# A change to a kernel

A Trainium2 kernel in raw Bass. Each change is traced through the code before it is run; then its result is given, and at the end why.

## The inputs

From the reference program:

~~~python
kernel_name = 'mk_xattn_ffn_d1_seqx_r8_50bb1d'
~~~

The reference program's inputs, by name, type and shape:

~~~text
x: float32 [64, 64, 256]
ctx_2048: float32 [64, 64, 256]
L0_xattn_q_w: float32 [256, 256]
L0_xattn_q_b: float32 [256]
L0_xattn_k_w: float32 [256, 256]
L0_xattn_k_b: float32 [256]
L0_xattn_v_w: float32 [256, 256]
L0_xattn_v_b: float32 [256]
L0_xattn_k_img_w: float32 [256, 256]
L0_xattn_k_img_b: float32 [256]
L0_xattn_v_img_w: float32 [256, 256]
L0_xattn_v_img_b: float32 [256]
L0_xattn_o_w: float32 [256, 256]
L0_xattn_o_b: float32 [256]
L0_xattn_norm_q_w: float32 [256]
L0_xattn_norm_k_w: float32 [256]
L0_xattn_norm_k_img_w: float32 [256]
L0_ffn_gate_w: float32 [8, 256]
L0_ffn_w1: float32 [8, 352, 256]
L0_ffn_w2: float32 [8, 256, 176]
~~~

## The kernel

This version passes the check below. Parts that the changes do not touch are left out, as marked.

~~~python
from contextlib import ExitStack
import numpy as np
import concourse.bass as bass
from concourse import mybir
ALU = mybir.AluOpType
ACT = mybir.ActivationFunctionType
AX = mybir.AxisListType
F32 = mybir.dt.float32
F32R = mybir.dt.float32r
F16 = mybir.dt.float16
BF16 = mybir.dt.bfloat16
I32 = mybir.dt.int32
U32 = mybir.dt.uint32
P = 128
B, L, D = 64, 64, 256
NH, HD = 16, 16
NE, FI = 8, 176
KC = D // P
NB = P // L
T = B * L
NT = T // P
NPAIR = NH // 2
NQ = NPAIR // KC
# ... lines 24 to 29 stand in the diff
ROW = D + 2
# ... lines 31 to 35 left out
FA, FB = P, FI - P
# ... lines 37 to 43 stand in the diff
        self.slot = s % SKEW
        self.par = s % 2
        self.quad = j + s // SKEW
        self.pair = j * 2 + s // 2
        self.live = not isinstance(j, int) or 0 <= self.n < NT
        self.twins = j * 2 + s // 2
def need(eng, sem, value):
    if isinstance(value, int) and value <= 0:
        return
    eng.wait_ge(sem, value)
def need_alone(eng, passed, sem, value):
# ... lines 55 to 67 stand in the diff
    def sem(name):
        return stack.enter_context(nc.semaphore(name))
    bank = stack.enter_context(nc.psum_tensor("bank", [P, 8, 512], F32))
    ident = sb("ident", [P, P], F32)
# ... lines 72 to 79 left out
    one_neg = sb("one_neg", [P, 2], F32)
# ... lines 81 to 90 stand in the diff
    we_l = sb("we_l", [P, NE * EW], F32R)
    x1 = sb("x1", [P, NT, D], F32)
# ... lines 93 to 100 stand in the diff
    xt_l = sb("xt_l", [P, 2, KC, P], F32R)
    ct_h = sb("ct_h", [P, 2, KC, P], F32R)
    ct_l = sb("ct_l", [P, 2, KC, P], F32R)
    square = sb("square", [P, 2, D], BF16)
    sumsq = sb("sumsq", [P, 2, 2], F32)
    ms_eps = sb("ms_eps", [P, 2, 2], F32)
    r_qk = sb("r_qk", [P, 2, 2], F32)
# ... lines 108 to 112 left out
    qn = late[:, 0:D]
# ... lines 114 to 120 left out
    wp_f = probs[:, :, :].rearrange("p a b -> p (a b)")
    r_sum = sb("r_sum", [P, 2, NH], F32)
    att = sb("att", [P, 2, NH, HD], F32)
    at_h = sb("at_h", [P, 2, KC, P], F32R)
    at_l = sb("at_l", [P, 2, KC, P], F32R)
# ... lines 126 to 134 stand in the diff
    top_no = sb("top_no", [P, 2, 2], F32)
    gap = sb("gap", [P, 2, 2], F32)
    e_gap = sb("e_gap", [P, 2, 2], F32)
# ... lines 138 to 144 stand in the diff
    place_f = sb("place_f", [P, 2, 2], F32)
# ... lines 146 to 149 left out
    tables = square[0:1, :, :].rearrange("p a d -> p (a d)").bitcast(I32)
# ... lines 151 to 156 stand in the diff
    hst_h, hst_l, au_h, au_l = xt_h, xt_l, at_h, at_l
# ... lines 158 to 167 left out
    cum = cum.rearrange("p (a e) -> p a e", a=2)
# ... lines 169 to 175 stand in the diff
        return kp[:, t.par, part].rearrange("p b c q l -> p (c q) b l")
    def q_part(dst, t, g):
        return dst[g * 2 * HD:(g + 1) * 2 * HD, t.par, :, :, g, :].rearrange("p b c l -> p c b l")
    def q_bank(g):
        return kq_bank[g * 2 * HD:(g + 1) * 2 * HD, 0:D].rearrange("p (c b l) -> p c b l", c=KC, b=NB)
# ... lines 181 to 186 stand in the diff
    row_sent = [sem(f"row_sent{s}") for s in range(SKEW)]
    pads_sent = sem("pads_sent")
    sp_passed, pool_passed, dve_passed, pe_passed = (sem(n) for n in ("sp_passed", "pool_passed", "dve_passed", "pe_passed"))
    pool_setup = sem("pool_setup")
    dve_setup = sem("dve_setup")
# ... lines 192 to 205 stand in the diff
    y_sent = [sem(f"y_sent{r}") for r in range(4)]
    names2 = """h2_transposed h2_h_ready h2_l_ready gate_up silu_ready act_ready act_transposed
        au_h_ready au_l_ready y_done y_ready""".split()
    F = {n: sem(n) for n in names2}
    fin_loaded = [sem(f"fin_loaded{g}") for g in range(NT // 2)]
# ... lines 211 to 218 stand in the diff
    mo_bank = bank[:, 7, :]
# ... lines 220 to 227 stand in the diff
        for e in range(first, NE, 2):
            at = eng.value_load(pad_at[0:1, e:e + 1], min_val=0, max_val=NE * REG)
            eng.dma_start(sorted_rows[bass.ds(at, P), :], pad_rows[:, :]).then_inc(pads_sent, 16)
    @block.sync
# ... lines 232 to 237 stand in the diff
        sp.dma_start(wp_f[:, WQK:2 * WQK], w_proj[:, WQK:2 * WQK]).then_inc(w_loaded[1], 16)
# ... lines 239 to 248 stand in the diff
        def load_weights(t):
            need_alone(sp, sp_passed, S["we_ready"], t.n - 1)
            sp.dma_start(we_f[:, t.par, :], w_exp[bass.ds(t.n * P, P), :]).then_inc(we_loaded[t.par], 16)
# ... lines 252 to 285 left out
        for r, at in enumerate(first_rows):
# ... lines 287 to 299 left out
    def _(pool):
        done = [0]
        def setup(ins):
            done[0] += 1
            ins.then_inc(pool_setup, 1)
        def after():
# ... lines 306 to 312 stand in the diff
        def weights_lo(t):
            need_alone(pool, pool_passed, S["we_h_ready"], t.n + 1)
            cols = bass.ds(t.n * WS, WS)
            pool.tensor_tensor(we_l[:, cols], we_f[:, t.par, :], we_h[:, cols].bitcast(F32),
                               ALU.subtract).then_inc(S["we_ready"], 1)
        def inv_sqrt(t, out_, tmp, in_, scale, eps, ready, mid, done_):
            need_alone(pool, pool_passed, ready, t.n + 1)
            pool.tensor_scalar(tmp, in_, scale, eps, ALU.mult, ALU.add).then_inc(mid, 1)
            need_alone(pool, pool_passed, mid, t.n + 1)
# ... lines 322 to 331 stand in the diff
            need_alone(pool, pool_passed, S["kn_ready"], t.n - 1)
            need_alone(pool, pool_passed, S["q_squared"], t.n + 1)
            inv_sqrt(t, r_qk[:, t.par, :], ms_eps[:, t.par, :], sumsq[:, t.par, :], 1.0 / D, 1e-6,
# ... lines 335 to 344 stand in the diff
            need_alone(pool, pool_passed, R["weight_set1"], a.pair + 1)
            pool.tensor_tensor(w[:, 0, :], one_e[:, :], one_neg[:, :], ALU.pow).then_inc(R["weight_set2"], 1)
            need_alone(pool, pool_passed, R["weight_set2"], a.pair + 1)
            pool.tensor_tensor(w[:, 1, :], e_gap[:, pp, :], w[:, 0, :], ALU.mult).then_inc(R["weight_set3"], 1)
        def send(t):
            need_alone(pool, pool_passed, S["row2_ready"], t.n + 1)
            pool.tensor_copy(row[:, :, t.slot, D:D + 1].bitcast(I32), result_row[:, :, bass.ds(t.n, 1)]
                             ).then_inc(S["ids_set"], 1)
            need_alone(pool, pool_passed, S["ids_set"], t.n + 1)
            need_alone(pool, pool_passed, R["place_set"], t.pair + 1)
            need_alone(pool, pool_passed, R["weight_set3"], t.pair + 1)
            for k in range(2):
                pool.indirect_dma_start(
                    sorted_rows, bass.IndirectOffsetOnAxis(ap=place_i[:, t.slot // 2, k, t.par:t.par + 1], axis=0),
                    row[:, k, t.slot, :], None, bounds_check=ROWS - 1, oob_is_err=False
                ).then_inc(row_sent[t.slot], 16)
        def turn(j, s):
            if Tile(j, s + 1).live:
                ctx_lo(Tile(j, s + 1))
            if Tile(j, s + 2).live:
# ... lines 365 to 374 stand in the diff
                weights_lo(Tile(j, s))
        setup(pool.memset(ident[:, :], 0.0))
# ... lines 377 to 381 left out
        setup(pool.affine_select(out=ident[:, :], in_=ident[:, :], compare_op=ALU.not_equal, fill=1.0,
                                 base=0, pattern=[[-1, P]], channel_multiplier=1))
# ... lines 384 to 389 left out
        setup(pool.affine_select(out=below[:, :], in_=below[:, :], compare_op=ALU.is_ge, fill=1.0,
                                 base=0, pattern=[[-1, P]], channel_multiplier=1))
        setup(pool.affine_select(out=upto[:, :, :], in_=upto[:, :, :], compare_op=ALU.is_ge, fill=0.0,
                                 base=0, pattern=[[1, NE], [-1, NE]], channel_multiplier=0))
# ... lines 394 to 429 left out
    def _(act):
# ... lines 431 to 435 left out
        def ln1_norm(t):
# ... lines 437 to 443 stand in the diff
            act.copy(k_parts(t, 0), kq_bank.rearrange("p (x b l) -> p x b l", b=NB, l=L)
                     ).then_inc(S["k_h_ready"], 1)
        def q_hi(t):
# ... lines 447 to 449 left out
            need(act, S["scored"], t.n - 1)
            for g in range(NQ):
# ... lines 452 to 458 stand in the diff
            act.wait_ge(we_loaded[t.par], (t.twins + 1) * 16)
            act.copy(we_h[:, bass.ds(t.n * WS, WS)], we_f[:, t.par, :]).then_inc(S["we_h_ready"], 1)
        def row_copy(t):
            act.wait_ge(S["row_ready"], t.n + 1)
# ... lines 463 to 470 left out
        def k_square(t):
# ... lines 472 to 502 stand in the diff
            act.activation(probs[:, t.par, :], score_bank, ACT.Exp).then_inc(S["probs_ready"], 1)
        def k_scale(t):
            act.wait_ge(S["qk_rstd"], t.n + 1)
# ... lines 506 to 529 stand in the diff
                static = isinstance(j, int)
                t.twins_ok = not static or t.n >= 2
                t.quads_ok = not static or t.n >= 4
                t.at = t.n if static else bass.ds(t.n, 1)
                return t
# ... lines 535 to 556 left out
            if tile(0).live:
                weights_hi(tile(0))
# ... lines 559 to 588 stand in the diff
        split_hi(1)
# ... lines 590 to 628 left out
    def _(dve):
        done = [0]
        def setup(ins):
            done[0] += 1
# ... lines 633 to 640 stand in the diff
        setup(dve.memset(neg_max[:, :, :].rearrange("p u n -> p (u n)").bitcast(F32), 0.0))
        setup(dve.memset(v_sb[:, :, :, :, :], 1.0))
        setup(dve.memset(v_bd[:, :, :, :, :], 0.0))
# ... lines 644 to 655 stand in the diff
            after()
            dve.wait_ge(bias_parts_ready, 2)
# ... lines 658 to 709 left out
        def att_lo(t):
            dve.wait_ge(S["at_h_ready"], t.n + 1)
            need(dve, S["o_projected"], t.n - 1)
            dve.tensor_tensor(at_l[:, t.par, :, :], av_bank[:, 0:D].rearrange("p (c n) -> p c n", c=KC),
# ... lines 714 to 725 stand in the diff
            need_alone(dve, dve_passed, S["ln2_stats"], t.n + 1)
            dve.bn_aggr(mean_var2[:, t.par, :], stats2[:, t.par, :]).then_inc(S["ln2_mean"], 1)
        def ln2_norm(t):
# ... lines 729 to 735 stand in the diff
                dve.wait_ge(pool_setup, SETUP_POOL)
            need_alone(dve, dve_passed, S["logit_ready"], b.n + 1)
            for m in range(2):
                dve.max(top8[:, m, :], logit[:, m, :]).then_inc(R["tops"], 1)
# ... lines 740 to 742 left out
            dve.tensor_tensor(gap[:, pp, :], top8[:, :, 1], top8[:, :, 0], ALU.subtract).then_inc(R["gap_ready"], 1)
            dve.wait_ge(R["no_ready"], a.pair * 3 + 2)
            dve.tensor_copy(top_no[:, :, :], top8_no[:, :, 0:2]).then_inc(R["no_ready"], 1)
            dve.wait_ge(R["no_ready"], a.pair * 3 + 3)
            for k in range(2):
                dve.tensor_tensor(chosen[:, pp, k, :, :], expert_no[:, :].unsqueeze(1).to_broadcast([P, 2, NE]),
                                  top_no[:, :, k:k + 1].to_broadcast([P, 2, NE]), ALU.is_equal
                                  ).then_inc(R["choice_ready"], 1)
            dve.wait_ge(R["choice_ready"], a.pair * 3 + 2)
# ... lines 752 to 758 stand in the diff
            dve.wait_ge(R["place_ready"], a.pair + 1)
            dve.tensor_tensor(filled[:, :], filled[:, :], counts[:, 2 * NE:3 * NE], ALU.add
                              ).then_inc(R["filled_new"], 1)
            dve.tensor_tensor(place_of[:, :, :, :], chosen[:, pp, :, :, :],
                              place[:, :, :].unsqueeze(1).to_broadcast([P, 2, 2, NE]), ALU.mult
                              ).then_inc(R["place_sel"], 1)
            dve.wait_ge(R["place_sel"], a.pair + 1)
            dve.tensor_reduce(place_f[:, :, :], place_of[:, :, :, :], AX.X, ALU.add).then_inc(R["place_sum"], 1)
            dve.wait_ge(R["place_sum"], a.pair + 1)
            if a.sent is not None:
                dve.wait_ge(row_sent[a.slot], a.sent)
                dve.wait_ge(row_sent[b.slot], a.sent)
            dve.tensor_copy(place_i[:, pp, :, :], place_f[:, :, :]).then_inc(R["place_set"], 1)
        def turn(j, s):
            def tile(lag):
                t = Tile(j, s - lag)
                static = isinstance(j, int)
                t.twins_ok = not static or t.n >= 2
                t.quads_ok = not static or t.n >= 4
                t.at = t.n if static else bass.ds(t.n, 1)
                t.sent = t.quad * 32 if t.quads_ok else None
                return t
# ... lines 781 to 800 left out
            if ahead:
# ... lines 802 to 829 stand in the diff
# ... lines 830 to 902 left out
    def _(pe):
        pe.wait_ge(pool_setup, SETUP_POOL_FIRST)
        QM, KM, VM, OM = range(4)
        def three(dst, a_h, a_l, b_h, b_l, start, stop):
# ... lines 907 to 920 stand in the diff
        def tr_k(t):
            pe.wait_ge(S["kn_ready"], t.n + 1)
# ... lines 923 to 934 left out
        def score_max(t):
# ... lines 936 to 946 left out
            ins.then_inc(S["max_scored"], 1)
        def weigh(t):
# ... lines 949 to 955 stand in the diff
                    ins = pe.matmul(av_bank[b * L:(b + 1) * L, g * 2 * VW:(g + 1) * 2 * VW],
# ... lines 957 to 976 stand in the diff
            pe.transpose(mo_bank[:, 0:P // 2].bitcast(BF16), neg_max[:, t.par, :], ident_b[:, :]
                         ).then_inc(S["neg_max_transposed"], 1)
        def tr_att(t):
            pe.wait_ge(S["att_ready"], t.n + 1)
            for c in range(KC):
# ... lines 982 to 993 stand in the diff
            pe.wait_ge(S["q_l_ready"], NQ * t.n + NQ)
            pe.wait_ge(S["max_found"], t.n + 1)
            for b in range(NB):
                for c in range(KC):
# ... lines 998 to 1003 left out
                    for gh in range(NQ // 2):
# ... lines 1005 to 1034 stand in the diff
            pe.matmul(c[:, 2 * NE:3 * NE], ones_b[:, :], a, start=True, stop=False)
            pe.matmul(c[:, 2 * NE:3 * NE], ones_b[:, :], b, start=False, stop=True).then_inc(R["routed"], 1)
        def turn(j, s):
            static = isinstance(j, int)
            i = j * SKEW + s
            def tile(lag):
                return Tile(j, s - lag)
            def seen(value):
                return min(value, NT) if static else value
# ... lines 1044 to 1054 left out
                tr_q(tile(1))
# ... lines 1056 to 1087 stand in the diff
            for c in range(KC):
                ins = pe.transpose(bank[:, p, c * P:(c + 1) * P], hs[:, r, c * P:(c + 1) * P], ident[:, :])
            ins.then_inc(F["h2_transposed"], 1)
# ... lines 1091 to 1102 left out
        def down(m, p, w, last):
# ... lines 1104 to 1106 left out
            for n in range(2):
                w_h, w_l = (t[:, 2 * KC * FI + n * D:][:, bass.ds(w, D)] for t in (we_h, we_l))
                ins = three(bank[:, 6 + p, 0:D], au_h[:, p, n, :], au_l[:, p, n, :], w_h, w_l, n == 0, n == 1)
# ... lines 1110 to 1116 stand in the diff
            i = j * RING + r
# ... lines 1118 to 1131 left out
    first, last = 2, NT // SKEW - 1
# ... lines 1133 to 1148 left out
def kernel(**inputs):
    import concourse.bacc as bacc
    from concourse.bass_utils import run_bass_kernel_spmd
    def get(name):
        return np.ascontiguousarray(inputs[name])
# ... lines 1154 to 1157 left out
    w_proj = np.stack([weight("L0_xattn_q_w"), weight("L0_xattn_k_img_w"), w_v, weight("L0_xattn_o_w")], 1)
    bias = np.concatenate([get("L0_xattn_q_b"), get("L0_xattn_k_img_b"), get("L0_xattn_v_img_b")[v_order],
                           get("L0_xattn_o_b")])
# ... lines 1161 to 1163 left out
    w2b[:FB] = w2[FA:]
# ... lines 1165 to 1174 stand in the diff
        "norm_q": get("L0_xattn_norm_q_w"),
# ... lines 1176 to 1185 left out
~~~

## The check

Each version is built for the chip and then run in the instruction-level simulator with its race detector on. The run must end, and the outputs must be finite and agree with the reference within bounds. A version can fail by a data race, a semaphore race, a deadlock, NaN or inf, wrong values, a read of memory that it has not written, or a refusal by the build. The simulator fills memory that was never written with NaN and refuses most reads of bytes that still belong to an earlier tile.

## Change 1, to the kernel above

~~~diff
--- before.py
+++ after.py
@@ -24,6 +24,7 @@
 KX = D + HD
 VW = HD + 1
 IMG_LEN = 257
+DG = D + NE
 assert L <= IMG_LEN
 REG = T + P
 ROWS = NE * REG + P
@@ -37,7 +38,7 @@
 WS = NE * EW // NT
 assert WS * NT == NE * EW
 SKEW = 4
-LAST = NT + 7
+LAST = NT + 6
 class Tile:
     def __init__(self, j, s):
         self.n = j * SKEW + s
@@ -55,13 +56,13 @@
     need(eng, sem, value)
     if not isinstance(value, int):
         eng.sem_inc(passed, 1)
-def build(nc, x, ctx_t, w_proj, w_exp, w_gate, bias, norm_q, norm_k, out):
+def build(nc, x, ctx_t, w_proj, w_out, w_exp, w_gate, bias, norm_q, norm_k, out):
     sorted_rows = nc.dram_tensor("sorted_rows", (ROWS, ROW), F32, kind="Internal").ap()
     expert_out = nc.dram_tensor("expert_out", (2 * T, D), F32, kind="Internal").ap()
     with ExitStack() as stack:
-        build_in(nc, stack, x, ctx_t, w_proj, w_exp, w_gate, bias, norm_q, norm_k, out,
+        build_in(nc, stack, x, ctx_t, w_proj, w_out, w_exp, w_gate, bias, norm_q, norm_k, out,
                  sorted_rows, expert_out)
-def build_in(nc, stack, x, ctx_t, w_proj, w_exp, w_gate, bias, norm_q, norm_k, out,
+def build_in(nc, stack, x, ctx_t, w_proj, w_out, w_exp, w_gate, bias, norm_q, norm_k, out,
              sorted_rows, expert_out):
     def sb(name, shape, dt):
         return stack.enter_context(nc.sbuf_tensor(name, shape, dt))
@@ -81,10 +82,14 @@
     zero_one = sb("zero_one", [2, 2], F32)
     ones_row_f = sb("ones_row_f", [P, P], F32)
     ones_row = sb("ones_row", [P, P], F32R)
-    bias_hl = sb("bias_hl", [P, 4 * D], F32R)
-    wp_h = sb("wp_h", [P, 4, KC, D], F32R)
-    wp_l = sb("wp_l", [P, 4, KC, D], F32R)
-    gate_w = sb("gate_w", [P, KC, NE], F32)
+    bias_hl = sb("bias_hl", [P, 4, DG], F32R)
+    wp_h = sb("wp_h", [P, 4, KC, DG], F32R)
+    wp_l = sb("wp_l", [P, 4, KC, DG], F32R)
+    gate_in = sb("gate_in", [P, KC * NE + KC], F32)
+    gate_c = sb("gate_c", [P, KC, NE], F32)
+    gate_b = sb("gate_b", [P, KC, NE], F32)
+    gate_o = sb("gate_o", [2, NE], F32)
+    x_gate = sb("x_gate", [P, SKEW, NE], F32)
     qk_norm = sb("qk_norm", [P, D], F32)
     we_f = sb("we_f", [P, 2, WS], F32)
     we_h = sb("we_h", [P, NE * EW], F32R)
@@ -93,8 +98,8 @@
     ctx_in = sb("ctx_in", [P, 2, KC * P], F32)
     stats = sb("stats", [P, 2, 6], F32)
     mean_var = sb("mean_var", [P, 2, 2], F32)
-    veps = sb("veps", [P, 2, 1], F32)
-    rstd = sb("rstd", [P, 2, 1], F32)
+    veps = sb("veps", [P, SKEW, 1], F32)
+    rstd = sb("rstd", [P, SKEW, 1], F32)
     shift = sb("shift", [P, 2, 1], F32)
     xn = sb("xn", [P, 2, D], F32)
     xt_h = sb("xt_h", [P, 2, KC, P], F32R)
@@ -126,9 +131,8 @@
     stats2 = sb("stats2", [P, 2, 6], F32)
     mean_var2 = sb("mean_var2", [P, 2, 2], F32)
     veps2 = sb("veps2", [P, 2, 1], F32)
-    rstd2 = sb("rstd2", [P, 2, 1], F32)
+    rstd2 = sb("rstd2", [P, SKEW, 1], F32)
     row = sb("row", [P, 2, SKEW, ROW], F32)
-    ht = sb("ht", [P, 2, KC, P], F32)
     logit = sb("logit", [P, 2, NE], F32)
     top8 = sb("top8", [P, 2, 8], F32)
     top8_no = sb("top8_no", [P, 2, 8], U32)
@@ -138,7 +142,6 @@
     one_e = sb("one_e", [P, 2], F32)
     chosen = sb("chosen", [P, 2, 2, 2, NE], F32)
     chosen_b = sb("chosen_b", [P, 2, 2, NE], BF16)
-    counts = sb("counts", [P, 3 * NE], F32)
     filled = sb("filled", [P, NE], F32)
     place = sb("place", [P, 2, NE], F32)
     place_of = sb("place_of", [P, 2, 2, NE], F32)
@@ -151,6 +154,9 @@
     slot_row, slot_w = tables[:, 0:NSLOT], tables[:, NSLOT:2 * NSLOT]
     k_norm = row[:, 1, 0, 0:D]
     bias_f = row[0:2, 0, :, 0:D]
+    wo_in = row[:, 1, 2:4, 0:D]
+    gate_w = gate_in[:, 0:KC * NE].rearrange("p (c e) -> p c e", c=KC)
+    o_bias = gate_in[:, KC * NE:KC * NE + KC]
     def words(t, pattern):
         return t.rearrange(pattern)
     hs = late[:, 0:RING * ROW].rearrange("p (r d) -> p r d", r=RING)
@@ -169,7 +175,9 @@
     tiles_i, count_i, pad_at = tiles_i.bitcast(I32), count_i.bitcast(I32), pad_at.bitcast(I32)
     fin_in = [we[:, n * 4 * D:(n + 1) * 4 * D].bitcast(F32).rearrange("p (k m d) -> p k m d", k=2, m=2)
               for we in (we_h, we_l) for n in range(NT // 4)]
-    count_cols = slice(P, P + 3 * NE)
+    gate_cols = slice(D, DG)
+    count_cols = slice(320, 320 + 3 * NE)
+    mean_cols, fold_cols, o_cols = slice(352, 352 + NE), slice(368, 368 + KC * NE), slice(392, 392 + NE)
     def flat(t):
         return t.rearrange("p q l -> p (q l)")
     def k_parts(t, part):
@@ -181,6 +189,7 @@
     x_first, x_second, x_third, x_rest = sem("x_first"), sem("x_second"), sem("x_third"), sem("x_rest")
     w_loaded = [sem("w_qk_loaded"), sem("w_vo_loaded")]
     bias_loaded, norms_loaded, gate_w_loaded = sem("bias_loaded"), sem("norms_loaded"), sem("gate_w_loaded")
+    wo_loaded = sem("wo_loaded")
     ctx_loaded = [sem(f"ctx_loaded{p}") for p in range(2)]
     we_loaded = [sem(f"we_loaded{p}") for p in range(2)]
     v_spread = [sem(f"v_spread{p}") for p in range(2)]
@@ -192,14 +201,16 @@
     bias_cleared = sem("bias_cleared")
     q_cleared = sem("q_cleared")
     w_hi_ready, bias_parts_ready = sem("w_hi_ready"), sem("bias_parts_ready")
+    mean_ready, gate_centred = sem("mean_ready"), sem("gate_centred")
+    fold_ready, gate_done = sem("fold_ready"), sem("gate_done")
     names = """ln1_stats ln1_mean ln1_veps ln1_rstd ln1_shift xn_ready x_transposed xt_h_ready xt_l_ready
         ct_h_ready ct_ready k_projected projected v_ready q_squared k_squared qk_veps qk_rstd qn_ready kn_ready
         k_transposed k_h_ready k_l_ready q_transposed q_h_ready q_l_ready max_scored max_found neg_hi_ready neg_max_ready
         neg_max_transposed neg_max_t_ready scored probs_ready weighed sum_inverted att_ready
         att_transposed at_h_ready at_l_ready o_projected x1_ready ln2_stats ln2_mean ln2_veps
-        ln2_rstd row_ready row2_ready h_transposed ht_ready gated logit_ready we_h_ready we_ready ids_set""".split()
+        ln2_rstd row_ready row2_ready x_gate_ready logit_ready we_h_ready we_ready ids_set""".split()
     S = {n: sem(n) for n in names}
-    pair_names = "tops no_ready gap_ready choice_ready e_gap_ready routed counts_ready place_ready filled_new place_sel place_sum place_set weight_set1 weight_set2 weight_set3".split()
+    pair_names = "tops no_ready gap_ready choice_ready e_gap_ready routed place_ready filled_new place_sel place_sum place_set weight_set1 weight_set2 weight_set3".split()
     R = {n: sem(n) for n in pair_names}
     plan = sem("plan")
     hs_loaded = [sem(f"hs_loaded{r}") for r in range(RING)]
@@ -211,8 +222,8 @@
     fin_stored = sem("fin_stored")
     fin_sum1, fin_sum2 = sem("fin_sum1"), sem("fin_sum2")
     tr_bank = bank[:, 0, :]
-    qv_bank = bank[:, 1, :]
-    k_bank = bank[:, 2, :]
+    qp_bank = bank[:, 1, :]
+    kv_bank = bank[:, 2, :]
     kq_bank = bank[:, 3, :]
     score_bank = bank[:, 4:6, :].rearrange("p a b -> p (a b)")
     av_bank = bank[:, 6, :]
@@ -220,8 +231,9 @@
     block = stack.enter_context(nc.Block())
     SETUP_POOL = 21
     SETUP_POOL_FIRST = 6
-    SETUP_DVE = 12
-    SETUP_DVE_QK = 10
+    SETUP_DVE = 15
+    SETUP_DVE_QK = 13
+    SETUP_DVE_ONES = 8
     WQK = 2 * KC * D
     def send_pads(eng, first):
         eng.wait_ge(plan, 1)
@@ -232,6 +244,7 @@
     def _(sp):
         x_v = x.rearrange("(t p) d -> p t d", p=P)
         sp.dma_start(x1[:, 0:2, :], x_v[:, 0:2, :]).then_inc(x_first, 16)
+        sp.dma_start(gate_in[:, :], w_gate).then_inc(gate_w_loaded, 16)
         sp.dma_start(wp_f[:, 0:WQK], w_proj[:, 0:WQK]).then_inc(w_loaded[0], 16)
         sp.dma_start(ctx_in[:, 0, :], ctx_t[0:P, :]).then_inc(ctx_loaded[0], 16)
         sp.dma_start(bias_f, bias.rearrange("r (m d) -> r m d", m=4)).then_inc(bias_loaded, 16)
@@ -239,10 +252,10 @@
         sp.dma_start(qk_norm[:, :], norm_q.partition_broadcast(P)).then_inc(norms_loaded, 16)
         sp.dma_start(k_norm, norm_k.partition_broadcast(P)).then_inc(norms_loaded, 16)
         sp.dma_start(ctx_in[:, 1, :], ctx_t[P:2 * P, :]).then_inc(ctx_loaded[1], 16)
+        sp.dma_start(wo_in, w_out.rearrange("p (c d) -> p c d", c=KC)).then_inc(wo_loaded, 16)
         sp.dma_start(we_f[:, 0, :], w_exp[0:P, :]).then_inc(we_loaded[0], 16)
         sp.dma_start(x1[:, 2:8, :], x_v[:, 2:8, :]).then_inc(x_second, 16)
         sp.dma_start(we_f[:, 1, :], w_exp[P:2 * P, :]).then_inc(we_loaded[1], 16)
-        sp.dma_start(gate_w[:, :, :], w_gate.rearrange("p (c e) -> p c e", c=KC)).then_inc(gate_w_loaded, 16)
         def load_ctx(t):
             need_alone(sp, sp_passed, S["ct_ready"], t.n - 1)
             sp.dma_start(ctx_in[:, t.par, :], ctx_t[bass.ds(t.n * P, P), :]).then_inc(ctx_loaded[t.par], 16)
@@ -306,7 +319,7 @@
             pool.wait_ge(pool_setup, done[0])
         def ctx_lo(t):
             need_alone(pool, pool_passed, S["ct_h_ready"], t.n + 1)
-            need_alone(pool, pool_passed, S["projected"], t.n - 1)
+            need_alone(pool, pool_passed, S["k_projected"], t.n - 1)
             src = ctx_in[:, t.par, :].rearrange("p (c n) -> p c n", c=KC)
             pool.tensor_tensor(ct_l[:, t.par, :, :], src, ct_h[:, t.par, :, :].bitcast(F32),
                                ALU.subtract).then_inc(S["ct_ready"], 1)
@@ -322,10 +335,10 @@
             pool.tensor_tensor(out_, tmp, half_neg[:, 0:tmp.shape[1]], ALU.pow).then_inc(done_, 1)
         def ln1(t):
             need_alone(pool, pool_passed, S["xn_ready"], t.n - 1)
-            inv_sqrt(t, rstd[:, t.par, :], veps[:, t.par, :], mean_var[:, t.par, 1:2], 1.0, 1e-5,
+            inv_sqrt(t, rstd[:, t.slot, :], veps[:, t.slot, :], mean_var[:, t.par, 1:2], 1.0, 1e-5,
                      S["ln1_mean"], S["ln1_veps"], S["ln1_rstd"])
             need_alone(pool, pool_passed, S["ln1_rstd"], t.n + 1)
-            pool.tensor_scalar(shift[:, t.par, :], mean_var[:, t.par, 0:1], rstd[:, t.par, :], -1.0, ALU.mult, ALU.mult
+            pool.tensor_scalar(shift[:, t.par, :], mean_var[:, t.par, 0:1], rstd[:, t.slot, :], -1.0, ALU.mult, ALU.mult
                                ).then_inc(S["ln1_shift"], 1)
         def qk_rms(t):
             need_alone(pool, pool_passed, S["qn_ready"], t.n - 1)
@@ -335,10 +348,10 @@
                      S["k_squared"], S["qk_veps"], S["qk_rstd"])
         def ln2(t):
             need_alone(pool, pool_passed, S["row_ready"], t.n - 1)
-            inv_sqrt(t, rstd2[:, t.par, :], veps2[:, t.par, :], mean_var2[:, t.par, 1:2], 1.0, 1e-5,
+            inv_sqrt(t, rstd2[:, t.slot, :], veps2[:, t.par, :], mean_var2[:, t.par, 1:2], 1.0, 1e-5,
                      S["ln2_mean"], S["ln2_veps"], S["ln2_rstd"])
         def weights(a, b, pp):
-            need_alone(pool, pool_passed, R["e_gap_ready"], a.pair + 1)
+            need_alone(pool, pool_passed, R["e_gap_ready"], (a.pair + 1) * 2)
             need_alone(pool, pool_passed, S["row2_ready"], b.n + 1)
             w = row[:, :, a.slot:a.slot + 2, D + 1:D + 2].rearrange("p k m d -> p k (m d)")
             pool.tensor_scalar(one_e[:, :], e_gap[:, pp, :], 1.0, 1.0, ALU.mult, ALU.add).then_inc(R["weight_set1"], 1)
@@ -365,10 +378,10 @@
                 ln1(Tile(j, s + 2))
             if Tile(j, s).live:
                 qk_rms(Tile(j, s))
-            if s % 2 == 1 and Tile(j, s - 7).live:
-                weights(Tile(j, s - 7), Tile(j, s - 6), (s - 7) // 2 % 2)
-            if Tile(j, s - 7).live:
-                send(Tile(j, s - 7))
+            if s % 2 == 0 and Tile(j, s - 6).live:
+                weights(Tile(j, s - 6), Tile(j, s - 5), (s - 6) // 2 % 2)
+            if Tile(j, s - 6).live:
+                send(Tile(j, s - 6))
             if Tile(j, s - 3).live:
                 ln2(Tile(j, s - 3))
             if Tile(j, s).live:
@@ -437,7 +450,7 @@
             act.wait_ge(S["ln1_shift"], t.n + 1)
             need(act, S["x_transposed"], t.n - 1)
             act.activation(xn[:, t.par, :], x1[:, t.at, :], ACT.Identity, bias=shift[:, t.par, :],
-                           scale=rstd[:, t.par, :]).then_inc(S["xn_ready"], 1)
+                           scale=rstd[:, t.slot, :]).then_inc(S["xn_ready"], 1)
         def k_hi(t):
             act.wait_ge(S["k_transposed"], t.n + 1)
             need(act, S["scored"], t.n - 1)
@@ -452,7 +465,7 @@
                 act.copy(q_part(qp_h, t, g), q_bank(g)).then_inc(S["q_h_ready"], 1)
         def ctx_hi(t):
             act.wait_ge(ctx_loaded[t.par], (t.twins + 1) * 16)
-            need(act, S["projected"], t.n - 1)
+            need(act, S["k_projected"], t.n - 1)
             act.copy(ct_h[:, t.par, :, :], ctx_in[:, t.par, :].rearrange("p (c n) -> p c n", c=KC)
                      ).then_inc(S["ct_h_ready"], 1)
         def weights_hi(t):
@@ -472,31 +485,27 @@
             act.wait_ge(S["k_projected"], t.n + 1)
             need(act, S["k_squared"], t.n)
             need(act, S["qk_veps"], t.n - 1)
-            act.activation(square[:, 1, :], k_bank[:, 0:D], ACT.Square,
+            act.activation(square[:, 1, :], kv_bank[:, 0:D], ACT.Square,
                            accum_out=sumsq[:, t.par, 1:2]).then_inc(S["k_squared"], 1)
         def q_square(t):
             act.wait_ge(S["projected"], t.n + 1)
             need(act, S["q_squared"], t.n)
-            act.activation(square[:, 0, :], qv_bank[:, 0:D], ACT.Square,
+            act.activation(square[:, 0, :], qp_bank[:, 0:D], ACT.Square,
                            accum_out=sumsq[:, t.par, 0:1]).then_inc(S["q_squared"], 1)
         def v_copy(t):
+            act.wait_ge(S["k_projected"], t.n + 1)
             if t.twins_ok:
                 act.wait_ge(v_spread[t.par], t.twins * 64)
             else:
                 act.wait_ge(dve_setup, SETUP_DVE)
             act.copy(v_sb[:, t.par, :, :, 0:HD],
-                     qv_bank[:, D:2 * D].rearrange("p (q g d) -> p q g d", q=2, g=NPAIR)
+                     kv_bank[:, D:2 * D].rearrange("p (q g d) -> p q g d", q=2, g=NPAIR)
                      ).then_inc(S["v_ready"], 1)
         def att_hi(t):
             act.wait_ge(S["att_transposed"], t.n + 1)
             need(act, S["o_projected"], t.n - 1)
             act.copy(at_h[:, t.par, :, :], av_bank[:, 0:D].rearrange("p (c n) -> p c n", c=KC)
                      ).then_inc(S["at_h_ready"], 1)
-        def ht_copy(t):
-            act.wait_ge(S["h_transposed"], t.n + 1)
-            need(act, S["gated"], t.n - 1)
-            act.copy(ht[:, t.par, :, :], tr_bank[:, 0:D].rearrange("p (c n) -> p c n", c=KC)
-                     ).then_inc(S["ht_ready"], 1)
         def softmax_exp(t):
             act.wait_ge(S["scored"], t.n + 1)
             need(act, S["weighed"], t.n - 1)
@@ -506,24 +515,14 @@
             need(act, S["k_transposed"], t.n - 1)
             dst = kn[:, t.par, :].rearrange("p (q x) -> p q x", q=2)[:, :, 0:D].rearrange(
                 "p q (g r d) -> p q g r d", g=NPAIR, r=2)[:, :, :, 0, :]
-            act.activation(dst, k_bank[:, 0:D].rearrange("p (g q d) -> p q g d", g=NPAIR, q=2), ACT.Copy,
+            act.activation(dst, kv_bank[:, 0:D].rearrange("p (g q d) -> p q g d", g=NPAIR, q=2), ACT.Copy,
                            scale=r_qk[:, t.par, 1:2]).then_inc(S["kn_ready"], 1)
-        def logits_copy(t):
-            act.wait_ge(S["gated"], t.n + 1)
-            if t.choice is not None:
-                act.wait_ge(R["no_ready"], t.choice)
-            act.copy(logit[:, t.par, :], av_bank[:, 0:NE]).then_inc(S["logit_ready"], 1)
-        def counts_copy(pair, used, gated):
-            act.wait_ge(R["routed"], pair + 1)
-            if gated is not None:
-                act.wait_ge(S["gated"], gated)
-            if used:
-                act.wait_ge(R["filled_new"], pair)
-                act.wait_ge(R["place_ready"], pair)
-            act.copy(counts[:, :], av_bank[:, count_cols]).then_inc(R["counts_ready"], 1)
-        def gap_exp(pair, pp):
-            act.wait_ge(R["gap_ready"], pair + 1)
-            act.activation(e_gap[:, pp, :], gap[:, pp, :], ACT.Exp).then_inc(R["e_gap_ready"], 1)
+        def gap_exp(a, b, pp):
+            act.wait_ge(R["gap_ready"], a.pair + 1)
+            act.wait_ge(S["ln2_rstd"], b.n + 1)
+            for m, t in enumerate((a, b)):
+                act.activation(e_gap[:, pp, m:m + 1], gap[:, pp, m:m + 1], ACT.Exp, scale=rstd2[:, t.slot, :]
+                               ).then_inc(R["e_gap_ready"], 1)
         def turn(j, s):
             def tile(lag):
                 t = Tile(j, s - lag)
@@ -559,30 +558,21 @@
                 k_scale(tile(0))
             if tile(4).live:
                 row_copy(tile(4))
-            if tile(4).live:
-                ht_copy(tile(4))
             if tile(2).live:
                 softmax_exp(tile(2))
-            if s % 2 == 0 and tile(6).live:
-                counts_copy(tile(6).pair, not isinstance(j, int) or tile(6).n >= 2,
-                            tile(4).n + 1 if tile(4).live else None)
-                gap_exp(tile(6).pair, (s - 6) // 2 % 2)
-            if tile(4).live:
-                t = tile(4)
-                before = (j * 2 + (s - 6) // 2 + 1) * 3
-                t.choice = before if not isinstance(j, int) or t.n >= 2 else None
-                logits_copy(t)
+            if s % 2 == 1 and tile(5).live:
+                gap_exp(tile(5), tile(4), (s - 5) // 2 % 2)
         def split_hi(n):
             act.wait_ge(w_loaded[n], 16)
-            act.copy(wp_h[:, 2 * n:2 * n + 2, :, :].rearrange("p m c n -> p (m c n)"), wp_f[:, n * WQK:(n + 1) * WQK]
-                     ).then_inc(w_hi_ready, 1)
+            act.copy(wp_h[:, 2 * n:2 * n + 2, :, 0:D], wp_f[:, n * WQK:(n + 1) * WQK].rearrange(
+                "p (m c n) -> p m c n", m=2, c=KC)).then_inc(w_hi_ready, 1)
         t = Tile(0, 0)
         t.at = 0
         split_hi(0)
         ctx_hi(t)
         act.wait_ge(bias_loaded, 16)
         act.wait_ge(bias_cleared, 1)
-        act.copy(bias_hl[0:2, :].rearrange("r (m d) -> r m d", m=4), bias_f).then_inc(bias_parts_ready, 1)
+        act.copy(bias_hl[0:2, :, 0:D], bias_f).then_inc(bias_parts_ready, 1)
         act.wait_ge(pool_setup, SETUP_POOL_FIRST)
         act.activation(bias_f, bias_f, ACT.Copy, scale=zero_one[:, 1:2]).then_inc(bias_parts_ready, 1)
         ln1_norm(t)
@@ -633,8 +623,8 @@
             ins.then_inc(dve_setup, 1)
         def after():
             dve.wait_ge(dve_setup, done[0])
-        bias_h4 = bias_hl[0:2, :].rearrange("r (m d) -> r m d", m=4)
-        dve.memset(bias_hl[:, :].bitcast(F32), 0.0).then_inc(bias_cleared, 1)
+        bias_h4 = bias_hl[0:2, :, 0:D]
+        dve.memset(bias_hl[:, :, :].bitcast(F32), 0.0).then_inc(bias_cleared, 1)
         setup(dve.memset(ones_row_f[:, :], 0.0))
         after()
         setup(dve.memset(ones_row_f[0:2, :], 1.0))
@@ -644,12 +634,39 @@
         setup(dve.memset(late[:, D:D + 4 * KX], 0.0))
         after()
         setup(dve.tensor_copy(ones_row[:, :], ones_row_f[:, :]))
+        after()
+        setup(dve.memset(ones_row_f[:, :], 1.0 / D))
+        def centre_gate():
+            dve.wait_ge(gate_w_loaded, 16)
+            dve.wait_ge(mean_ready, 1)
+            dve.tensor_tensor(gate_c[:, :, :], gate_w, mo_bank[:, mean_cols].unsqueeze(1).to_broadcast([P, KC, NE]),
+                              ALU.subtract).then_inc(gate_centred, 1)
+            dve.wait_ge(gate_centred, 1)
+            for c in range(KC):
+                dve.tensor_scalar(gate_b[:, c, :], gate_c[:, c, :], o_bias[:, c:c + 1], float(D), ALU.mult, ALU.mult
+                                  ).then_inc(gate_centred, 1)
+            split_gate(0, gate_c[:, :, :])
+        def split_gate(m, w):
+            setup(dve.tensor_copy(wp_h[:, m, :, gate_cols], w))
+            after()
+            setup(dve.tensor_tensor(wp_l[:, m, :, gate_cols], w, wp_h[:, m, :, gate_cols].bitcast(F32), ALU.subtract))
+        def fold_gate():
+            dve.wait_ge(fold_ready, 1)
+            o_gate, o_hl = mo_bank[0:2, o_cols], bias_hl[0:2, 3, gate_cols]
+            dve.tensor_scalar(gate_o[:, :], o_gate, zero_one[:, 1:2], None, ALU.mult).then_inc(gate_done, 1)
+            dve.tensor_copy(o_hl, o_gate).then_inc(gate_done, 1)
+            fold = mo_bank[:, fold_cols].rearrange("p (c e) -> p c e", c=KC)
+            dve.tensor_copy(wp_h[:, 3, :, gate_cols], fold).then_inc(gate_done, 1)
+            dve.wait_ge(gate_done, 3)
+            dve.scalar_tensor_tensor(o_hl, o_hl.bitcast(F32), zero_one[:, 0:1], gate_o[:, :], ALU.mult, ALU.add
+                                     ).then_inc(gate_done, 1)
+            dve.tensor_tensor(wp_l[:, 3, :, gate_cols], fold, wp_h[:, 3, :, gate_cols].bitcast(F32), ALU.subtract
+                              ).then_inc(gate_done, 1)
         def split_lo(n):
             dve.wait_ge(w_hi_ready, n + 1)
-            setup(dve.tensor_tensor(wp_l[:, 2 * n:2 * n + 2, :, :].rearrange("p m c n -> p (m c n)"),
-                                    wp_f[:, n * WQK:(n + 1) * WQK],
-                                    wp_h[:, 2 * n:2 * n + 2, :, :].rearrange("p m c n -> p (m c n)").bitcast(F32),
-                                    ALU.subtract))
+            setup(dve.tensor_tensor(wp_l[:, 2 * n:2 * n + 2, :, 0:D],
+                                    wp_f[:, n * WQK:(n + 1) * WQK].rearrange("p (m c n) -> p m c n", m=2, c=KC),
+                                    wp_h[:, 2 * n:2 * n + 2, :, 0:D].bitcast(F32), ALU.subtract))
         def split_biases():
             dve.wait_ge(pool_setup, SETUP_POOL_FIRST)
             setup(dve.tensor_scalar(zero_one[:, 0:1], zero_one[:, 1:2], -2.0, 1.0, ALU.mult, ALU.add))
@@ -714,12 +731,17 @@
                               at_h[:, t.par, :, :].bitcast(F32), ALU.subtract).then_inc(S["at_l_ready"], 1)
         def q_scale(t):
             dve.wait_ge(S["qk_rstd"], t.n + 1)
-            dve.wait_ge(S["v_ready"], t.n + 1)
             need(dve, S["q_transposed"], t.n)
-            dve.scalar_tensor_tensor(qn, qv_bank[:, 0:D], r_qk[:, t.par, 0:1], qk_norm[:, :], ALU.mult, ALU.mult).then_inc(S["qn_ready"], 1)
+            dve.scalar_tensor_tensor(qn, qp_bank[:, 0:D], r_qk[:, t.par, 0:1], qk_norm[:, :], ALU.mult, ALU.mult).then_inc(S["qn_ready"], 1)
+        def gate_of_x(t):
+            dve.wait_ge(S["projected"], t.n + 1)
+            dve.tensor_scalar(x_gate[:, t.slot, :], qp_bank[:, gate_cols], veps[:, t.slot, :], rstd[:, t.slot, :],
+                              ALU.mult, ALU.mult).then_inc(S["x_gate_ready"], 1)
         def residual(t):
             dve.wait_ge(S["o_projected"], t.n + 1)
             dve.tensor_tensor(x1[:, t.at, :], mo_bank[:, 0:D], x1[:, t.at, :], ALU.add).then_inc(S["x1_ready"], 1)
+            dve.tensor_tensor(logit[:, t.par, :], mo_bank[:, gate_cols], x_gate[:, t.slot, :], ALU.add
+                              ).then_inc(S["logit_ready"], 1)
             need_alone(dve, dve_passed, S["x1_ready"], t.n + 1)
             dve.bn_stats(stats2[:, t.par, :], x1[:, t.at, :]).then_inc(S["ln2_stats"], 1)
             need(dve, S["row_ready"], t.n - 1)
@@ -729,7 +751,7 @@
             dve.wait_ge(S["ln2_rstd"], t.n + 1)
             if t.quads_ok:
                 dve.wait_ge(row_sent[t.slot], t.quad * 32)
-            dve.tensor_scalar(row[:, 0, t.slot, 0:D], x1[:, t.at, :], mean_var2[:, t.par, 0:1], rstd2[:, t.par, :],
+            dve.tensor_scalar(row[:, 0, t.slot, 0:D], x1[:, t.at, :], mean_var2[:, t.par, 0:1], rstd2[:, t.slot, :],
                               ALU.subtract, ALU.mult).then_inc(S["row_ready"], 1)
         def choose(a, b, pp):
             if a.first:
@@ -752,7 +774,8 @@
             dve.tensor_tensor(chosen_b[:, pp, :, :], chosen[:, pp, 0, :, :], chosen[:, pp, 1, :, :], ALU.add
                               ).then_inc(R["choice_ready"], 1)
         def route(a, b, pp):
-            dve.wait_ge(R["counts_ready"], a.pair + 1)
+            dve.wait_ge(R["routed"], a.pair + 1)
+            counts = mo_bank[:, count_cols]
             dve.tensor_tensor(place[:, :, :], counts[:, 0:2 * NE].rearrange("p (m e) -> p m e", m=2),
                               filled[:, :].unsqueeze(1).to_broadcast([P, 2, NE]), ALU.add
                               ).then_inc(R["place_ready"], 1)
@@ -802,28 +825,29 @@
                 ln1_mean(ahead)
             if tile(1).live:
                 q_lo(tile(1))
-            routed_first = s % 2 == 1 and tile(7).live and isinstance(j, int) and not tile(3).live
-            if routed_first:
-                route(tile(7), tile(6), (s - 7) // 2 % 2)
             if tile(4).live:
                 ln2_norm(tile(4))
             if tile(3).live:
                 att_lo(tile(3))
-            if s % 2 == 0 and tile(6).live:
-                a = tile(6)
-                a.first = isinstance(j, int) and a.n == 0
-                choose(a, tile(5), (s - 6) // 2 % 2)
-            if s % 2 == 1 and tile(7).live and not routed_first:
-                route(tile(7), tile(6), (s - 7) // 2 % 2)
+            if s % 2 == 1 and tile(5).live:
+                route(tile(5), tile(4), (s - 5) // 2 % 2)
+            if isinstance(j, int) and j == s == 0:
+                fold_gate()
             if tile(0).live:
+                gate_of_x(tile(0))
                 q_scale(tile(0))
             if tile(3).live:
                 residual(tile(3))
+            if s % 2 == 0 and tile(4).live:
+                a = tile(4)
+                a.first = isinstance(j, int) and a.n == 0
+                choose(a, tile(3), (s - 4) // 2 % 2)
         for n in range(2):
             t = Tile(0, n)
             t.at = n
             ln1_stats(t, x_first)
             ln1_mean(t)
+        centre_gate()
         split_lo(0)
         split_biases()
         assert done[0] == SETUP_DVE_QK, done[0]
@@ -907,14 +931,13 @@
             pe.matmul(dst, a_h, b_h, start=start, stop=False)
             pe.matmul(dst, a_h, b_l, start=False, stop=False)
             return pe.matmul(dst, a_l, b_h, start=False, stop=stop)
-        def project(dst, a_h, a_l, m):
+        def project(dst, a_h, a_l, m, cols):
             for c in range(KC):
-                three(dst, a_h[:, c, :], a_l[:, c, :], wp_h[:, m, c, :], wp_l[:, m, c, :], c == 0, False)
-            return pe.matmul(dst, ones_row[:, :], bias_hl[:, m * D:(m + 1) * D], start=False, stop=True)
+                three(dst, a_h[:, c, :], a_l[:, c, :], wp_h[:, m, c, 0:cols], wp_l[:, m, c, 0:cols], c == 0, False)
+            return pe.matmul(dst, ones_row[:, :], bias_hl[:, m, 0:cols], start=False, stop=True)
         def tr_x(t):
             pe.wait_ge(S["xn_ready"], t.n + 1)
             need(pe, S["xt_l_ready"], t.n)
-            need(pe, S["ht_ready"], t.n - 4)
             for c in range(KC):
                 ins = pe.transpose(tr_bank[:, c * P:(c + 1) * P], xn[:, t.par, c * P:(c + 1) * P], ident[:, :])
             ins.then_inc(S["x_transposed"], 1)
@@ -949,7 +972,6 @@
             pe.wait_ge(S["probs_ready"], t.n + 1)
             pe.wait_ge(v_spread[t.par], (t.twins + 1) * 64)
             need(pe, S["at_l_ready"], t.n)
-            need(pe, S["logit_ready"], t.n - 1)
             for b in range(NB):
                 for g in range(NPAIR):
                     at = (b * NPAIR + g) * L
@@ -957,20 +979,22 @@
                                     probs[:, t.par, at:at + L],
                                     v_bd[:, t.par, b, :, g * VW:(g + 1) * VW], start=True, stop=True)
             ins.then_inc(S["weighed"], 1)
-        def project_kq(t):
+        def project_kv(t):
             pe.wait_ge(S["ct_ready"], t.n + 1)
+            need(pe, S["kn_ready"], t.n)
+            need(pe, S["v_ready"], t.n)
+            if t.first:
+                pe.wait_ge(dve_setup, SETUP_DVE)
+            project(kv_bank[:, 0:2 * D].rearrange("p (m d) -> p m d", m=2), ct_h[:, t.par], ct_l[:, t.par],
+                    slice(KM, VM + 1), D).then_inc(S["k_projected"], 1)
+        def project_q(t):
             need(pe, S["qn_ready"], t.n)
-            need(pe, S["kn_ready"], t.n)
+            need(pe, S["x_gate_ready"], t.n)
             if t.first:
                 pe.wait_ge(dve_setup, SETUP_DVE_QK)
-            project(k_bank[:, 0:D], ct_h[:, t.par], ct_l[:, t.par], KM).then_inc(S["k_projected"], 1)
             pe.wait_ge(S["xt_h_ready"], t.n + 1)
             pe.wait_ge(S["xt_l_ready"], t.n + 1)
-            project(qv_bank[:, 0:D], xt_h[:, t.par], xt_l[:, t.par], QM)
-        def project_v(t):
-            if t.first:
-                pe.wait_ge(dve_setup, SETUP_DVE)
-            project(qv_bank[:, D:2 * D], ct_h[:, t.par], ct_l[:, t.par], VM).then_inc(S["projected"], 1)
+            project(qp_bank[:, 0:DG], xt_h[:, t.par], xt_l[:, t.par], QM, DG).then_inc(S["projected"], 1)
         def tr_max(t):
             pe.wait_ge(S["neg_max_ready"], t.n + 1)
             need(pe, S["x1_ready"], t.n - 1)
@@ -982,12 +1006,6 @@
                 ins = pe.transpose(av_bank[:, c * P:(c + 1) * P],
                                    att[:, t.par, c * 8:(c + 1) * 8, :].rearrange("p h d -> p (h d)"), ident[:, :])
             ins.then_inc(S["att_transposed"], 1)
-        def tr_h(t):
-            pe.wait_ge(S["row_ready"], t.n + 1)
-            pe.wait_ge(S["xt_l_ready"], t.xt_read)
-            for c in range(KC):
-                ins = pe.transpose(tr_bank[:, c * P:(c + 1) * P], row[:, 0, t.slot, c * P:(c + 1) * P], ident[:, :])
-            ins.then_inc(S["h_transposed"], 1)
         def score(t):
             pe.wait_ge(S["neg_max_t_ready"], t.n + 1)
             pe.wait_ge(S["k_l_ready"], t.n + 1)
@@ -1005,30 +1023,39 @@
                         ins = pe.matmul(dst[:, gh * P:(gh + 1) * P], head_of[:, (b * KC + c) * NQ // 2 + gh, :],
                                         neg_max_t[:, t.par, :], start=False, stop=gh == NQ // 2 - 1)
             ins.then_inc(S["scored"], 1)
-        def gate(t):
-            pe.wait_ge(S["ht_ready"], t.n + 1)
-            if t.att_read is not None:
-                pe.wait_ge(S["at_l_ready"], t.att_read)
-            need(pe, S["logit_ready"], t.n)
-            if t.first:
-                pe.wait_ge(gate_w_loaded, 16)
-            for half in range(2):
-                rows = slice(half * 64, half * 64 + 64)
-                for c in range(KC):
-                    ins = pe.matmul(av_bank[rows, 0:NE], ht[:, t.par, c, rows], gate_w[:, c, :],
-                                    start=(c == 0), stop=(c == KC - 1))
-            ins.then_inc(S["gated"], 1)
         def project_out(t):
             pe.wait_ge(S["at_h_ready"], t.n + 1)
             pe.wait_ge(S["at_l_ready"], t.n + 1)
             if t.max_read is not None:
                 pe.wait_ge(S["neg_max_t_ready"], t.max_read)
-            project(mo_bank[:, 0:D], at_h[:, t.par], at_l[:, t.par], OM).then_inc(S["o_projected"], 1)
-        def count_rows(pair, pp, att_read):
+            need(pe, S["logit_ready"], t.n)
+            if t.first:
+                pe.wait_ge(gate_done, 5)
+            project(mo_bank[:, 0:DG], at_h[:, t.par], at_l[:, t.par], OM, DG).then_inc(S["o_projected"], 1)
+        def gate_mean():
+            pe.wait_ge(gate_w_loaded, 16)
+            pe.wait_ge(dve_setup, SETUP_DVE_ONES)
+            for c in range(KC):
+                ins = pe.matmul(mo_bank[:, mean_cols], ones_row_f[:, :], gate_w[:, c, :], start=c == 0, stop=c == KC - 1)
+            ins.then_inc(mean_ready, 1)
+        def gate_fold():
+            pe.wait_ge(wo_loaded, 16)
+            pe.wait_ge(gate_centred, 1 + KC)
+            fold = mo_bank[:, fold_cols]
+            for c in range(KC):
+                for n in range(KC):
+                    pe.matmul(fold[:, c * NE:(c + 1) * NE], wo_in[:, n, c * P:(c + 1) * P], gate_c[:, n, :],
+                              start=n == 0, stop=n == KC - 1)
+            for n in range(KC):
+                ins = pe.matmul(mo_bank[:, o_cols], ones_row_f[:, :], gate_b[:, n, :], start=n == 0, stop=n == KC - 1)
+            ins.then_inc(fold_ready, 1)
+        def count_rows(pair, pp, first):
             pe.wait_ge(R["choice_ready"], pair * 3 + 3)
-            pe.wait_ge(S["at_l_ready"], att_read)
+            if not first:
+                pe.wait_ge(R["filled_new"], pair)
+                pe.wait_ge(R["place_ready"], pair)
             a, b = chosen_b[:, pp, 0, :], chosen_b[:, pp, 1, :]
-            c = av_bank[:, count_cols]
+            c = mo_bank[:, count_cols]
             pe.matmul(c[:, 0:NE], below[:, :], a, start=True, stop=True)
             pe.matmul(c[:, NE:2 * NE], below[:, :], b, start=True, stop=False)
             pe.matmul(c[:, NE:2 * NE], ones_b[:, :], a, start=False, stop=True)
@@ -1056,32 +1083,24 @@
             if tile(0).live:
                 t = tile(0)
                 t.first = static and i == 0
-                project_kq(t)
+                for project_next in (project_q, project_kv) if t.first else (project_kv, project_q):
+                    project_next(t)
+            if static and i == 0:
+                gate_fold()
             if tile(2).live:
                 tr_max(tile(2))
-            if tile(0).live:
-                t = tile(0)
-                t.first = static and i == 0
-                project_v(t)
+            if s % 2 == 1 and tile(5).live:
+                count_rows(tile(5).pair, (s - 5) // 2 % 2, static and i == 5)
             if tile(3).live:
                 tr_att(tile(3))
             if tile(2).live:
                 score(tile(2))
-            if tile(4).live:
-                t = tile(4)
-                t.xt_read = seen(i + 1)
-                tr_h(t)
             if tile(3).live:
                 t = tile(3)
                 t.max_read = seen(i - 1)
+                t.first = static and i == 3
                 project_out(t)
-            if s % 2 == 0 and tile(6).live:
-                count_rows(tile(6).pair, (s - 6) // 2 % 2, seen(i - 2))
-            if tile(4).live:
-                t = tile(4)
-                t.att_read = seen(i - 2)
-                t.first = static and i == 4
-                gate(t)
+        gate_mean()
         turns_sp(pe, turn)
         def tr_hs(m, p, j, r):
             pe.wait_ge(hs_loaded[r], (j + 1) * 16)
@@ -1110,7 +1129,8 @@
             ins.then_inc(F["y_done"], 1)
         pe.wait_ge(plan, PLAN)
         pe.wait_ge(S["we_ready"], NT)
-        pe.wait_ge(S["ht_ready"], NT)
+        pe.wait_ge(S["x_gate_ready"], NT)
+        pe.wait_ge(S["logit_ready"], NT)
         pe.wait_ge(R["filled_new"], NT // 2)
         found = {}
         def turn2(j, r, static):
@@ -1165,10 +1185,13 @@
     w_exp = np.concatenate([w1, w2[:FA], w2b], 2).reshape(P, NT, WS).transpose(1, 0, 2).reshape(NT * P, WS)
     ctx_t = get("ctx_2048").reshape(NT, P, KC, P).transpose(0, 3, 2, 1).reshape(NT * P, KC * P)
     w_gate = get("L0_ffn_gate_w").T.reshape(KC, P, NE).transpose(1, 0, 2).reshape(P, KC * NE)
+    w_gate = np.concatenate([w_gate, get("L0_xattn_o_b").reshape(KC, P).T], 1)
+    w_out = get("L0_xattn_o_w").reshape(KC, P, D).transpose(1, 0, 2).reshape(P, KC * D)
     arrays = {
         "x": get("x").reshape(T, D),
         "ctx_t": ctx_t,
         "w_proj": w_proj.reshape(P, 4 * KC * D),
+        "w_out": w_out,
         "w_exp": w_exp,
         "w_gate": w_gate,
         "bias": np.stack([bias, bias]),
~~~

### Trace

1. Inventory, in diff order.
- `DG = D + NE` = 264, and `LAST` becomes NT+6 = 38.
- `w_out` is a new input.
- `bias_hl`, `wp_h` and `wp_l` widen to 264 columns. New tiles are `gate_in`, `gate_c`, `gate_b`, `gate_o` and `x_gate`. `veps`, `rstd` and `rstd2` get four slots. `ht` and `counts` go.
- `wo_in` aliases `row[:, 1, 2:4, 0:D]`.
- Counts move from `av_bank` (bank 6) to `mo_bank` (bank 7), columns 320:344. Setup results use columns 352, 368 and 392.
- New semaphores are `wo_loaded`, `mean_ready`, `gate_centred`, `fold_ready`, `gate_done` and `x_gate_ready`. `ht_ready`, `gated`, `h_transposed` and `counts_ready` go.
- Bank 1 is now q plus 8 gate columns; bank 2 is k and v.
- Setup counts become 15, 13 and 8.
- Pool `weights` and `send` move to lag 6. ACT loses `ht_copy`, `logits_copy` and `counts_copy`, and `gap_exp` is now per tile.
- DVE gains `centre_gate`, `fold_gate` and `gate_of_x`. `route` goes to lag 5 and `choose` to lag 4.
- PE gains `gate_mean` and `gate_fold`, and loses `tr_h` and `gate`.

2. Is the algebra sound? `gate_c` is the gate minus its mean over D, so x1·gate_c = (x1−mean)·gate. Its x part is xn·gate_c / rstd, and `gate_of_x` multiplies by veps·rstd = sqrt(veps) = 1/rstd. The mean term vanishes. The o part is att·(Wo·gate_c): `wo_in[:, n, c*P:...]` as lhsT sums over the output dimension. The bias is summed through 1/D rows with factor D. Omitting rstd2 keeps the order, and `scale=rstd2` in `gap_exp` restores the gap. The bias split gives row 0 = hi and row 1 = o − hi, from zero_one values (1, −1) and (0, 1). The values come out right.

3. Setup counts on DVE: ones memset, rows 0:2, neg_max, v_sb, v_bd, late and the copy make 7, and the 1/D memset makes 8 = `SETUP_DVE_ONES`. `split_gate` makes 10. `split_lo(0)` and two bias operations (the old total of 10 was 7+1+2) make 13. The remaining two give 15. `after()` stands between the copy of `ones_row_f` and its overwrite. The counts agree.

4. Are the new columns written before they are read? Q's gate columns come from `split_gate(0)`, and `project_q` waits for 13 first. O's come from `fold_gate`: three increments plus two make five, and `project_out` waits `gate_done, 5`. K and V take only 0:D. Q's gate bias stays zero from the memset of `bias_hl`. `gate_fold` waits `wo_loaded` and `gate_centred` 1+2 = 3. Every new operand has a writer in time.

5. A cycle at turn 0? PE runs `project_q`, `project_kv` (setup 15), then `gate_fold`. DVE's `fold_gate` waits `fold_ready`, and neither projection of tile 0 waits on it. At odd turn i, `count_rows` needs the `choose` of turn i−1, which follows the residual of turn i−1. No cycle appears. The last send is at turn 31+6 = 37, inside 38 turns.

6. Slot reuse. `veps[slot]` is rewritten by `ln1(n+4)`, which waits `ln1_mean` n+5. DVE issues that mean about turn n+2, after `gate_of_x(n)`. `rstd2[slot]` for n+4 follows `residual(n+4)`, past `gap_exp` at about turn n+5. `x_gate` is written at turn n and read at n+3 on one engine. These have room.

7. Removed waits on banks 1 and 2. `q_scale` lost `v_ready`, but V has moved to bank 2 and `project_kv` waits both `kn_ready` and `v_ready`. `project_q` waits `qn_ready` and `x_gate_ready`; `qn_ready` follows `q_squared` through `qk_rstd`. PE writes are therefore held back. The reads are looser: `q_square` (ACT) and `gate_of_x` (DVE) both wait `projected`, neither waits for the other, and in the first turns they read bank 1 with no order between them. The Trainium skill's PSUM page counts a ScalarE read against a VectorE read in one bank and quadrant as a collision. Whether the detector reports read against read cannot be told from the code, so the write cases matter more.

8. Bank 7 at an odd middle turn, i = 9. PE order: `project_kv`, `project_q`, `tr_max(7)`, `count_rows` for pair (4,5), `tr_att(6)`, `score(7)`, `project_out(6)`. DVE tail: `att_lo(6)`, `route(4,5)`, `gate_of_x(9)`, `q_scale(9)`, `residual(6)`. `route` reads `counts = mo_bank[:, count_cols]` twice, after `R["routed"] >= 3`. Can `project_out(6)` write bank 7 during those reads?

9. Its waits are `at_h_ready` 7, `at_l_ready` 7, `neg_max_t_ready` 8 and `logit_ready` 6. `at_l_ready` 7 is posted by `att_lo(6)`, issued before `route`. `logit_ready` 6 comes from `residual(5)` in turn 8. The producer of `neg_max_t_ready` is left out, but the printed DVE tail after `route` does not contain it. The waits of `score(7)` are k, q and max values of tile 7, and none is posted by `route` or later in that tail. So nothing makes PE wait for `place_ready` or `filled_new` here; only the next `count_rows` waits for them. In the other direction, `route` waits `routed`, which precedes `project_out`. The pair is unordered both ways.

10. Do the accesses collide? Bytes differ: 0:264 is written, 320:344 is read. But both are in bank 7 on all 128 partitions, and the PSUM page says TensorE writing and VectorE reading one bank and quadrant collide even at disjoint columns. The removed code honoured this: `counts_copy` waited `S["gated"]` before reading columns 128:152, though `gate` wrote only 0:8. That wait had no byte reason among the printed lines, and no counterpart came with the move to bank 7.

11. Does timing hide it? PE may be busy in `score(7)` while DVE begins `route`, which can separate the two in one run. That is timing, not order; when `score` ends early, `project_out` starts as `att_lo` completes, exactly when `route` starts. The first instance is turn 5, `project_out(2)` against `route(0,1)`, and it recurs at each odd turn with tile(3) live.

12. Neighbouring accesses. `count_rows` is behind `choice_ready`, and `choose` waits `logit_ready`, so residual's reads are finished. Of the semaphores that `residual` posts, `tr_max` waits only `x1_ready`, posted before residual's second bank-7 read (`logit`). The lines that produce `neg_max_ready` are left out and may order it, so this stays open. PE start flags reset bits only, and each group here completes before the next starts, so counts survive.

13. Weighing: values, counts, space growth and liveness hold. The fault met first is the unordered PE write of `project_out` against the DVE read of `counts` in bank 7, supported by the `q_square` / `gate_of_x` pair. The doubt is whether the detector works by bank or by bytes, and the removed `gated` wait suggests by bank. The expected failure is a data race of the PSUM bank kind.

Verdict before the run: it fails with a data race (chance of passing: 32 in 100).

### Result

The version failed with a data race.

~~~text
PsumBankConflict: PSUM bank conflict (core 0): DVE READ(bank) and the earlier Activation READ(bank) both use PSUM bank 1, partitions 0-31, and nothing orders them: the earlier instruction is Activation instruction #11 and engine DVE is only synchronized with Activation instructions through #7.
Prior Instruction I-1791 : ACT Activation wait:S[projected]>=1 out=[dt.bfloat16@square_set:[[512, 128], [1, 256]], dt.float32@sumsq_set:[[4, 128], [1, 1]]] in=[dt.float32@bank_set+512:[[4096, 128], [1, 256]], 0, 1, 0] func=ActivationFunctionType.Square  update:S[q_squared]++1
Current Instruction I-3083 : DVE TensorScalarPtr wait:S[projected]>=1 out=[dt.float32@x_gate_set:[[32, 128], [1, 8]]] in=[dt.float32@bank_set+768:[[4096, 128], [1, 8]], dt.float32@veps_set:[[4, 128], [1, 1]], dt.float32@rstd_set:[[4, 128], [1, 1]]] op0=AluOpType.mult reverse0=False op1=AluOpType.mult reverse1=False apply_transpose=False is_tensor_scalar_addr=False is_scalar_tensor_tensor=False is_tensor_tensor_scan=False negate_second_output=False  update:S[x_gate_ready]++1
~~~

## Trying a fix

Step 7 found it: `q_square` (Activation, I-1791) and `gate_of_x` (DVE, I-3083) read bank 1 behind `projected` alone, so `gate_of_x` must follow `q_squared`. Bank 7 needs order too: steps 9 and 12, and `count_rows` against the likely reader behind `neg_max_t_ready`.

~~~diff
--- before.py
+++ after.py
@@ -735,5 +735,5 @@
             dve.scalar_tensor_tensor(qn, qp_bank[:, 0:D], r_qk[:, t.par, 0:1], qk_norm[:, :], ALU.mult, ALU.mult).then_inc(S["qn_ready"], 1)
         def gate_of_x(t):
-            dve.wait_ge(S["projected"], t.n + 1)
+            dve.wait_ge(S["q_squared"], t.n + 1)
             dve.tensor_scalar(x_gate[:, t.slot, :], qp_bank[:, gate_cols], veps[:, t.slot, :], rstd[:, t.slot, :],
                               ALU.mult, ALU.mult).then_inc(S["x_gate_ready"], 1)
@@ -998,5 +998,5 @@
         def tr_max(t):
             pe.wait_ge(S["neg_max_ready"], t.n + 1)
-            need(pe, S["x1_ready"], t.n - 1)
+            need(pe, S["logit_ready"], t.n - 1)
             pe.transpose(mo_bank[:, 0:P // 2].bitcast(BF16), neg_max[:, t.par, :], ident_b[:, :]
                          ).then_inc(S["neg_max_transposed"], 1)
@@ -1090,10 +1090,11 @@
             if tile(2).live:
                 tr_max(tile(2))
-            if s % 2 == 1 and tile(5).live:
-                count_rows(tile(5).pair, (s - 5) // 2 % 2, static and i == 5)
             if tile(3).live:
                 tr_att(tile(3))
             if tile(2).live:
                 score(tile(2))
+            if s % 2 == 1 and tile(5).live:
+                count_rows(tile(5).pair, (s - 5) // 2 % 2, static and i == 5)
+                pe.wait_ge(R["filled_new"], tile(5).pair + 1)
             if tile(3).live:
                 t = tile(3)
~~~

`q_squared` puts the DVE read behind the Activation read. In bank 7, `score` waits `neg_max_t_ready` before `count_rows`; `filled_new` then holds `project_out` until `route` has read the counts, and `logit_ready` holds `tr_max` behind both residual reads. `att_lo`, already awaited by `project_out`, precedes `route`, so no cycle is visible. The risk is a left-out consumer whose waits no longer match the doubled `e_gap_ready` count, or another hidden conflict. A pass is likelier than not. Chance of passing: 77 in 100.

The patched version passed the check.

The run confirms that the patched version passes; it was not run on a chip. The `q_squared` wait cures the reported fault. The bank 7 hunks were not tested alone, and "Bank 7 needs order too" is unproven for step 12: left-out lines may already order `tr_max`. The move of `count_rows` also rests on left-out lines, since the reader behind `neg_max_t_ready` is not printed. The `filled_new` wait gives up any overlap of `route`'s count reads with `project_out`, and `count_rows` now follows `score`.

## Why change 1 failed

The PSUM page's rule goes by bank and quadrant, reads against reads included, so disjoint columns do not help. Before the change the only printed VectorE read of this bank, `q_scale`, waited for `qk_rstd`, which Pool's `qk_rms` posts after waiting for `q_squared`; the added read bypassed that chain.

On a chip, overlapping reads would go wrong: the page measured `PSUM_COLLISION` (status 1004), with mostly wrong data.

The trace in hindsight. The verdict of a data race was right, but the trace ranked a different pair first. Step 7 named the true pair, then set it aside: "so the write cases matter more".

Step 13 is false in "The fault met first is the unordered PE write of `project_out`". The reported pair is tile 0's in turn 0; `project_out(2)` against `route(0,1)` comes only in turn 5.

The result settles two doubts: between two engines in PSUM, reads count against reads, and the detector works by bank and quadrant, not bytes.

The bank 7 pair of steps 8 to 11 follows from the printed waits, with the producer of `neg_max_t_ready` left out, but no message reports it. The patched version orders it through `filled_new`.

Step 12 left `tr_max` open on left-out lines, and did not ask whether `count_rows` may write bank 7 while the output of `tr_max` is still being read. The patched version puts `count_rows` behind the `neg_max_t_ready` wait of `score`.

To carry over. When a change adds an access to a PSUM bank that a different engine also accesses in the same 32-partition quadrant, check that waits order the two accesses, directly or through other engines, even for two reads or disjoint columns; a shared wait on the producer gives two readers no order.
